# A change to a kernel

A Trainium2 kernel in raw Bass. Each change is traced through the code before it is run; then its result is given, and at the end why.

## The inputs

From the reference program:

~~~python
kernel_name = 'mk_xattn_ffn_d2_seqx_r4_0e161b'
~~~

The reference program's inputs, by name, type and shape:

~~~text
x: float32 [16, 128, 256]
ctx_1024: float32 [16, 128, 256]
mask_Bx1x1xS2_ik0: int32 [16, 1, 1, 128]
L0_xattn_Wq: float32 [256, 256]
L0_xattn_bq: float32 [256]
L0_xattn_Wk: float32 [256, 256]
L0_xattn_bk: float32 [256]
L0_xattn_Wv: float32 [256, 256]
L0_xattn_bv: float32 [256]
L0_xattn_gamma: float32 [256]
L0_xattn_beta: float32 [256]
L0_ffn_Wr: float32 [8, 256]
L0_ffn_br: float32 [8]
L0_ffn_Wl1: float32 [8, 256, 1024]
L0_ffn_bl1: float32 [8, 1024]
L0_ffn_Wl2: float32 [8, 512, 256]
L0_ffn_bl2: float32 [8, 256]
L0_ffn_biases_N: float32 [8]
L1_xattn_Wq: float32 [256, 1024]
L1_xattn_Wk: float32 [256, 1024]
L1_xattn_Wv: float32 [256, 1024]
L1_xattn_Wk_ip: float32 [256, 1024]
L1_xattn_Wv_ip: float32 [256, 1024]
L1_xattn_Wk_ap: float32 [256, 1024]
L1_xattn_Wv_ap: float32 [256, 1024]
L1_xattn_Wo: float32 [1024, 256]
L1_xattn_bo: float32 [256]
L1_xattn_rel_k: float32 [33, 64]
L1_xattn_rel_v: float32 [33, 64]
L1_xattn_alpha: float32 []
L1_xattn_beta: float32 []
L1_ffn_w1: float32 [1024, 256]
L1_ffn_conv_w: float32 [1024, 1, 3]
L1_ffn_conv_b: float32 [1024]
L1_ffn_w2: float32 [256, 1024]
~~~

## The kernel

This version passes the check below. Parts that the changes do not touch are left out, as marked.

~~~python
from contextlib import ExitStack
import itertools
import numpy as np
import concourse.bass as bass
from concourse import mybir
F32 = mybir.dt.float32
BF16 = mybir.dt.bfloat16
I32 = mybir.dt.int32
U32 = mybir.dt.uint32
ALU = mybir.AluOpType
ACT = mybir.ActivationFunctionType
X = mybir.AxisListType.X
P = 128
NB = 16
D = 256
KD = D // P
NH = 16
DH0 = D // NH
STRIP = 32
HPT = P // STRIP
# ... lines 21 to 24 left out
EPS = 1e-5
TEXT, IMG = 77, 16
# ... lines 27 to 29 left out
TOPK = 2
# ... lines 31 to 34 left out
class Link:
    def __init__(self, eng, sem, per):
        self.eng, self.sem, self.per, self.n, self.base = eng, sem, per, 0, 0
    def begin(self, b):
        self.base, self.n = b * self.per, 0
    def add(self, ins):
        ins.then_inc(self.sem, 1)
        self.n += 1
        assert self.n <= self.per, self.n
        return self.base + self.n
    def wait(self, count):
        apart(self.eng, self.sem, count)
    def __call__(self, ins):
        self.wait(self.add(ins))
    def end(self):
        assert self.n == self.per, (self.n, self.per)
def since(eng, sem, count):
    if isinstance(count, int) and count <= 0:
        return
    eng.wait_ge(sem, count)
def apart(eng, sem, count):
    if not isinstance(count, int):
        count = eng.to_reg(count)
        eng.wait_ge(sem, 1)
    since(eng, sem, count)
# ... lines 60 to 84 left out
def layer0(nc, t, shared):
    with ExitStack() as ctx:
        early, used = shared["early"], [0]
        def sb(name, shape, dt=F32):
            n = int(np.prod(shape[1:]))
            if dt != F32 or used[0] + n > early.shape[1]:
                return ctx.enter_context(nc.sbuf_tensor(name, shape, dt))
            a = early[:, used[0]:used[0] + n]
            used[0] += n
            if len(shape) == 3:
                a = a.rearrange("p (a b) -> p a b", a=shape[1])
            if len(shape) == 4:
                a = a.rearrange("p (a b c) -> p a b c", a=shape[1], b=shape[2])
            return a
        def ps(name, shape, dt=F32):
            return ctx.enter_context(nc.psum_tensor(name, shape, dt))
        def sem(name):
            shared["semaphores"].append(nc.alloc_semaphore(name=name))
            return shared["semaphores"][-1]
# ... lines 104 to 107 left out
        ident, before, ones = cst("ident"), cst("before"), cst("ones")
# ... lines 109 to 121 left out
        x_in = [sb(f"a_x{p}", [P, D]) for p in range(2)]
# ... lines 123 to 127 left out
        stat = sb("a_stat", [P, 3, 6])
        agg = sb("a_agg", [P, 3, 2])
        rstd = sb("a_rstd", [P, 3, 2])
        xn = [sb(f"a_xn{p}", [P, D]) for p in range(2)]
# ... lines 132 to 135 left out
        soft = [[sb(f"a_soft{p}{h}", [P, HPT // 2, MT0, P]) for h in range(2)] for p in range(2)]
        top = sb("a_top", [P, HPT, MT0])
# ... lines 138 to 164 left out
        last = sb("a_last", [P, 1])
# ... lines 166 to 169 left out
        S = [ps(f"a_S{j}", [P, MT0, P]) for j in range(HPT)]
# ... lines 171 to 177 left out
        s_in = [sem(f"a_in{p}") for p in range(2)]
# ... lines 179 to 189 left out
        l_pool = [sem(f"al_pool{k}") for k in range(3)]
# ... lines 191 to 213 left out
        def there(b):
            return not isinstance(b, int) or 0 <= b < NB
        def rows_of(d, b):
            return d[bass.ds(b, 1)].rearrange("o p d -> (o p) d")
# ... lines 218 to 229 left out
            def load(b, p):
                since(sp, g["xn"], b - 1)
                since(sp, g["keep"], b - 1)
                sp.dma_start(x_in[p][:, :], rows_of(t["x"], b)).then_inc(s_in[p], 16)
                sp.dma_start(mask_in[p][:, :], t["mask"][bass.ds(b, 1)].rearrange("o s -> (o s)").partition_broadcast(P))\
                    .then_inc(s_in[p], 16)
# ... lines 236 to 250 left out
            def steps(b, i, p):
                if there(b + 2):
                    load_context(b + 2, p)
                if there(b + 4):
                    load(b + 4, p)
                if there(b - 2):
                    store(b - 2, p)
                if there(b):
                    load_residual(b, p)
                if there(b):
                    shared["load_experts"](sp, i, p)
# ... lines 262 to 272 left out
            def inverse_std(link, eps, ready, done, b, k):
                apart(pool, ready, b + 1)
                link.begin(b)
                link(nc.gpsimd.tensor_scalar(rstd[:, k, 0:1], agg[:, k, 1:2], eps, None, ALU.add))
                nc.gpsimd.tensor_tensor(rstd[:, k, 1:2], rstd[:, k, 0:1], shared["mhalf"][:, :], ALU.pow).then_inc(done, 1)
# ... lines 278 to 293 left out
            def steps(b, i, p):
                if there(b + 3):
                    std(0, b + 3)
                if there(b - 2):
                    std(1, b - 2)
                    std(2, b - 2)
                if there(b - 1):
                    residual(b - 1, i - 1 + p, 1 - p)
                if there(b - 3):
                    scatter(b - 3, 1 - p)
# ... lines 304 to 307 left out
        def _(act):
# ... lines 309 to 351 left out
            def exp_scores(b):
                act.wait_ge(g["score"], b + 1)
                nc.scalar.activation(escore[:, bass.ds(b, 1), :].rearrange("p o e -> p (o e)"), score[:, :], ACT.Exp,
                                     bias=negmax[:, 0:1]).then_inc(g["esc"], 1)
# ... lines 356 to 387 left out
            def transposes(b, p):
                pe.wait_ge(g["xn"], b + 1)
                since(pe, g["k_sb"], b)
                for c in range(KD):
                    ins = nc.tensor.transpose(M[1][:, c * P:(c + 1) * P], xn[p][:, c * P:(c + 1) * P], ident)
                ins.then_inc(g["t_mm"], 1)
# ... lines 394 to 500 left out
        def _(dve):
            dve.wait_ge(s_const, 16)
            norm, out, pick, place = (Link(dve, s, n) for s, n in
# ... lines 504 to 607 left out
            def list_counts(b):
                place.begin(b)
                dve.wait_ge(g["pos_mm"], b + 1)
                done = place.add(nc.vector.tensor_tensor(at_row[:, :], T[1][:, D + NE:D + 2 * NE], base[:, :], ALU.add))
# ... lines 612 to 633 left out
            def steps(b, i, p):
                front, ahead, behind, lists = there(b + 3), there(b + 1), there(b - 2), there(b - 3)
                if behind:
                    den = denominators(b - 2)
                if front:
                    stats = norm_stats(b + 3, i + 1 + p, 1 - p)
# ... lines 640 to 645 left out
                if behind:
                    rows = out_rows(b - 2, p)
                if there(b):
                    maxima(b, 1)
                if behind:
                    rows = out_stats(rows)
# ... lines 652 to 659 left out
                if behind:
                    rows = rows_scaled(b - 2)
# ... lines 662 to 706 left out
def experts(nc, t, shared):
    with ExitStack() as ctx:
        def sb(name, shape, dt=F32):
            return ctx.enter_context(nc.sbuf_tensor(name, shape, dt))
        def ps(name, shape, dt=F32):
            return ctx.enter_context(nc.psum_tensor(name, shape, dt))
        def sem(name):
            shared["semaphores"].append(nc.alloc_semaphore(name=name))
            return shared["semaphores"][-1]
        a, z = CONST_AT["ident"]
        ident = shared["const"][:, a:z]
        w1, w2, b1, b2 = (shared[n] for n in ("w1", "w2", "b1", "b2"))
        tile_expert, tile_row = shared["tile_expert"], shared["tile_row"]
        rows = [sb(f"b_rows{p}", [P, D]) for p in range(2)]
# ... lines 721 to 738 left out
        s_clear = sem("b_clear")
        s_in = [sem(f"b_in{p}") for p in range(2)]
# ... lines 741 to 753 left out
        def there(n):
            return not isinstance(n, int) or 0 <= n < N_TILES
        block = ctx.enter_context(nc.Block())
        @block.sync
        def _(sp):
            def load(n, p):
                at = tile_row[0:1, n:n + 1] if isinstance(n, int) else tile_row[0:1, bass.ds(n, 1)]
                row = sp.value_load(at, min_val=0, max_val=NE * ROWS_E - P)
                since(sp, g["rt_mm"], n - 1)
                sp.dma_start(rows[p][:, :], t["lists"][bass.ds(row, P)]).then_inc(s_in[p], 16)
# ... lines 764 to 766 left out
            def steps(n, i, p):
                load(n, p)
                if there(n - 3):
                    store(n - 3, 1 - p)
# ... lines 771 to 778 left out
            def steps(n, i, p):
                pool.wait_ge(g["silu"], n + 1)
                pool.wait_ge(g["up"], n + 1)
                nc.gpsimd.tensor_tensor(up[p][:, :], up[p][:, :], gate[p][:, :], ALU.mult).then_inc(g["hid"], 1)
# ... lines 783 to 796 left out
            def steps(n, i, p):
                if there(n + 2):
                    rows_sb(n + 2, i + 1, p)
                act.wait_ge(g["ht_mm"], n + 1)
                since(act, g["y_mm"], n - 1)
                nc.scalar.activation(hidT[p][:, :, :], HT[:, :, :], ACT.Copy).then_inc(g["ht_sb"], 1)
                if there(n + 1):
                    activate(n + 1, 1 - p)
                if isinstance(n, int) and n < 4:
                    shared["load_layer1"](act, slice(2 * n, 2 * n + 2))
                if isinstance(n, int) and n == 3:
                    act.wait_ge(s_zero, 1)
                    for d in t["prob_rows"]:
                        act.dma_start(d, zeros[:, :].unsqueeze(1).to_broadcast([P, NH, BANDW])).then_inc(s_clear, 16)
# ... lines 811 to 818 left out
            def transposes(n, i, p):
                pe.wait_ge(s_in[p], 16 * (i + 1))
                since(pe, g["rt_sb"], n)
                for c in range(KD):
                    ins = nc.tensor.transpose(RT[:, c, :], rows[p][:, c * P:(c + 1) * P], ident)
                ins.then_inc(g["rt_mm"], 1)
# ... lines 825 to 861 left out
        def _(dve):
# ... lines 863 to 879 left out
            def hidden(n, i, p):
# ... lines 881 to 883 left out
                bias = b1[:, bass.ds(e, 1), :].rearrange("p o n -> p (o n)")
# ... lines 885 to 891 left out
            def steps(n, i, p):
                if there(n + 1):
                    hidden(n + 1, i + p, 1 - p)
                e = expert_of(dve, n)
                dve.wait_ge(g["y_mm"], n + 1)
                since(dve, s_out[p], 16 * i)
                nc.vector.tensor_tensor(out[p][:, :], Y[:, :], b2[:, bass.ds(e, 1), :].rearrange("p o n -> p (o n)"), ALU.add)\
                    .then_inc(g["y_sb"], 1)
# ... lines 900 to 903 left out
LEVELS = 127.0
HALF = P // 2
FLOOR = 1e-5
ROUND = 1.5 * 2.0 ** 23
# ... lines 908 to 915 left out
NS = len(STREAMS)
# ... lines 917 to 929 left out
TEXT_TILES = sum(s == 0 for s, _, _ in VALUE_TILES)
# ... lines 931 to 936 stand in the diff
# ... lines 937 to 941 left out
class Turns:
    def __init__(self):
        self.n, self.bank = 0, 0
# ... lines 945 to 947 left out
    def begin(self, b, i, p):
        if not isinstance(b, int) or b == 2 * LOOP_END:
            self.n, self.bank = self.at(i, p), self.at(0, p) % 2
        else:
            assert b in (0, NB - 1) or (self.n == self.at(i, p) and self.bank == self.n % 2), (b, self.n)
    def next(self):
        n, k = self.n, self.bank
        self.n, self.bank = n + 1, 1 - k
        return n, k
def attention1(nc, t, shared):
    with ExitStack() as ctx:
        def sb(name, shape, dt=F32):
            return ctx.enter_context(nc.sbuf_tensor(name, shape, dt))
        def ps(name, shape, dt=F32):
            return ctx.enter_context(nc.psum_tensor(name, shape, dt))
        def sem(name):
            shared["semaphores"].append(nc.alloc_semaphore(name=name))
            return shared["semaphores"][-1]
# ... lines 966 to 969 left out
        ident = cst("ident")
# ... lines 971 to 988 left out
        two = range(2)
        wf, wunit = [weights[f"Wk{s}"].rearrange("p k n -> p (k n)") for s, _ in SHORT], shared["ffn_unit"]
        x_in = [sb(f"c_x{p}", [P, D]) for p in two]
        pick = [sb(f"c_pick{p}", [P, TOPK], I32) for p in two]
        picked = [[sb(f"c_y{p}{k}", [P, D]) for k in range(TOPK)] for p in two]
# ... lines 994 to 999 stand in the diff
        xn = [sb(f"c_xn{p}", [P, D]) for p in two]
# ... lines 1001 to 1006 left out
        bias = [sb(f"c_bias{p}", [P, NH, TEXT]) for p in two]
        soft = [sb(f"c_soft{p}", [P, NH, P]) for p in two]
# ... lines 1009 to 1017 left out
        top = sb("c_top", [P, NS, NH])
        total = sb("c_total", [P, NS, NH])
        share = sb("c_share", [P, NS, NH])
# ... lines 1021 to 1025 left out
        S = ps("c_S", [P, NH, P])
        T = [ps(f"c_T{k}", [P, 512]) for k in two]
        O = [ps(f"c_O{h}", [P, MS, P]) for h in two]
        rel_d = [nc.dram_tensor(f"rel_windows{p}", (P, NH, RELW), F32, kind="Internal").ap() for p in two]
        prob_d = t["prob_rows"]
        short_kd = nc.dram_tensor("short_keys", (P, MT1, NB * NSHORT), F32, kind="Internal").ap()
        value_d = [nc.dram_tensor(f"values{s}", (NB * n, INNER), F32, kind="Internal").ap() for s, n in enumerate(ROWS_OF)]
# ... lines 1033 to 1043 left out
        s_clear = sem("c_clear")
# ... lines 1045 to 1051 left out
        s_in = [sem(f"c_in{p}") for p in two]
        s_pick = [sem(f"c_picked{p}") for p in two]
        s_relout = [sem(f"c_relout{h}") for h in two]
        s_relin = [sem(f"c_relin{p}") for p in two]
# ... lines 1056 to 1064 stand in the diff
             (taps[:, :, :], t["L1_conv_w"].rearrange("(m p) k -> p m k", p=P))]
        W_READY = 16 * len(W)
        def sheared(d, at, step, parts, width):
            part, head, _ = d.ap
# ... lines 1069 to 1077 stand in the diff
                    steps(b, b // 2, b % 2, False, b == NB - 1)
# ... lines 1079 to 1084 stand in the diff
        @block.sync
        def _(sp):
            def load(b, p):
                sp.dma_start(x_in[p][:, :], rows_of(t["x1"], b)).then_inc(s_in[p], 16)
            def load_context(b, p):
                sp.dma_start(cT[:, :, p, :], rows_of(t["ctxT"], b).rearrange("p (c n) -> p c n", c=KD)[:, :, 0:TEXT]).then_inc(s_ctx, 16)
            def load_keys(b, p):
                sp.dma_start(kT[:, :, p, TEXT:P], short_kd[:, :, bass.ds(b * NSHORT, NSHORT)]).then_inc(s_kin, 16)
# ... lines 1093 to 1095 left out
            def rel_in(b, i, p):
                for h in two:
                    apart(sp, s_relout[h], 16 * (b + 1))
                since(sp, g["s_sub"], 2 * (b - 1))
                sp.dma_start(bias[p][:, :, :], sheared(rel_d[p], P - 1, -1, P, TEXT)).then_inc(s_relin[p], 16)
            def prob_out(b, i, p):
                apart(sp, g["soft"], 2 * b + 2)
                since(sp, s_pin[p], 16 * i)
                sp.dma_start(prob_d[p][:, :, MAXREL:MAXREL + TEXT], soft[p][:, :, 0:TEXT]).then_inc(s_pout[p], 16)
            def band_in(b, i, p):
                sp.wait_ge(s_pout[p], 16 * (i + 1))
                sp.dma_start(band[p][:, :, 0:NSTEP - 1], sheared(prob_d[p], 1, 1, P, NSTEP - 1)).then_inc(s_pin[p], 16)
# ... lines 1108 to 1113 stand in the diff
                load(p, p)
# ... lines 1115 to 1120 left out
            sp.wait_ge(g["x2"], 1)
            load(2, 0)
# ... lines 1123 to 1140 left out
            def steps(b, i, p, first, last):
# ... lines 1142 to 1144 left out
                if p == 1 and there(b + 1):
                    apart(sp, g["s_mm"], 2 * b + 2)
                    for q in two:
                        load_keys(b + 1 + q, q)
                if not first and there(b + 1):
                    apart(sp, g["pv_mm"], 4 * b)
                    load_values(b + 1, 1 - p)
                if p == 1 and there(b + 3):
                    apart(sp, g["filled"], Turns.at(i, 1) + TO_KEYS)
# ... lines 1154 to 1165 stand in the diff
        @block.gpsimd
        def _(pool):
            lk = Link(pool, l_pool, 1)
            def gather(b, p):
                apart(pool, g["x2"], b - 1)
                apart(pool, g["pick"], b + 1)
                for k in range(TOPK):
                    nc.gpsimd.indirect_dma_start(picked[p][k][:, :], None, t["expert_out"],
                                                 bass.IndirectOffsetOnAxis(pick[p][:, k:k + 1], 0)).then_inc(s_pick[p], 16)
            def inverse_std(b, p):
                apart(pool, g["var"], b + 1)
                lk.begin(b)
                lk(nc.gpsimd.tensor_scalar(rstd[p][:, 0:1], agg[p][:, 1:2], EPS, None, ALU.add))
                nc.gpsimd.tensor_tensor(rstd[p][:, 1:2], rstd[p][:, 0:1], shared["mhalf"][:, :], ALU.pow).then_inc(g["rstd"], 1)
# ... lines 1180 to 1182 left out
                nc.gpsimd.tensor_tensor(x2b[p][:, :], x2[p][:, :], bo[:, :], ALU.add).then_inc(g["x2b"], 1)
            def normalise(b, p, h):
                hs = slice(h * HS, (h + 1) * HS)
                pool.wait_ge(g["share"], 2 * b + h + 1)
                for s, (a, z) in enumerate(STREAMS):
                    ins = nc.gpsimd.tensor_tensor(soft[p][:, hs, a:z], soft[p][:, hs, a:z],
                                                  share[:, s, hs].unsqueeze(2).to_broadcast([P, HS, z - a]), ALU.mult)
                ins.then_inc(g["soft"], 1)
            def tails(b, p):
                pool.wait_ge(g["soft"], 2 * b + 2)
# ... lines 1193 to 1200 stand in the diff
                nc.gpsimd.memset(steps_of[n][:, :], 0.0).then_inc(s_clear, 1)
            inverse_std(0, 0)
            gather(2, 0)
            inverse_std(1, 1)
            pool.wait_ge(s_w, W_READY)
            for m in range(MH):
                for k in range(3):
                    nc.gpsimd.tensor_scalar(shared["tap"][:, m, k, :], cst("halves"), taps[:, m, k:k + 1], None, ALU.mult)
            pool.wait_ge(s_folded, 3)
            residual(0, 0)
            def steps(b, i, p, first, last):
                if there(b + 2):
# ... lines 1213 to 1218 stand in the diff
                if there(b + 1):
                    residual(b + 1, 1 - p)
            by_batch(steps)(pool)
        @block.scalar
        def _(act):
            turns = Turns()
            def empty(dst, view, **kw):
                n, k = turns.next()
                act.wait_ge(g["filled"], n + 1)
# ... lines 1228 to 1263 left out
            def rows():
# ... lines 1265 to 1278 left out
            def exps(b, p, h):
                act.wait_ge(g["s_sub"], 2 * b + h + 1)
                hs = slice(h * HS, (h + 1) * HS)
                nc.scalar.activation(soft[p][:, hs, :], soft[p][:, hs, :], ACT.Exp).then_inc(g["s_exp"], 1)
            def bands():
                empty(bandT[:, :, :], parts(BT))
            def attended(b):
                since(act, g["y_mm"], b)
                for h in two:
                    act.wait_ge(g["pv_mm"], 4 * b + 2 * h + 2)
                    nc.scalar.activation(attT[:, h * MS:(h + 1) * MS, :], O[h][:, :, :], ACT.Copy).then_inc(g["o_sb"], 1)
            def probs(k):
# ... lines 1291 to 1297 stand in the diff
                rows()
# ... lines 1299 to 1301 left out
            assert turns.n == TURNS_AHEAD - 4
# ... lines 1303 to 1308 stand in the diff
                attended(b)
            def steps(b, i, p, first, last):
                turns.begin(b, i, p)
                if not first:
                    behind(b - 1)
                if p == 1 and there(b + 2):
                    projected(kT, PAIR_TILES[:2])
# ... lines 1316 to 1321 stand in the diff
                    rows()
                if p == 0 or not there(b + 2):
                    for h in two:
# ... lines 1325 to 1330 stand in the diff
            bands()
        @block.tensor
        def _(pe):
            pe.wait_ge(shared["s_layer1"], 16 * len(L1_EARLY))
            turns = Turns()
            def turn():
                n, k = turns.next()
                since(pe, g["emptied"], n - 1)
# ... lines 1339 to 1341 left out
            def transposes(parts):
                n, bank = turn()
                for j, part in enumerate(parts):
                    ins = nc.tensor.transpose(bank[0:part.shape[1], j * P:(j + 1) * P], part, ident)
                ins.then_inc(g["filled"], 1)
                return n
# ... lines 1348 to 1367 left out
            def rows(b, p):
# ... lines 1369 to 1493 left out
        def _(dve):
            front = Link(dve, l_front, 2)
# ... lines 1496 to 1501 left out
            def rows(b, i, p):
# ... lines 1503 to 1544 left out
            def shares(b, p, h):
# ... lines 1546 to 1553 left out
                nc.vector.tensor_tensor(share[:, :, hs], share[:, :, hs], coef[:, :, hs], ALU.mult).then_inc(g["share"], 1)
                sum_l.end()
            def ends(b, p):
                dve.wait_ge(g["tails"], b + 1)
                nc.vector.tensor_reduce(band[p][:, :, NSTEP - 1], far[:, :, :], X, ALU.add).then_inc(g["bandv"], 1)
            def output(b, i, p):
                dve.wait_ge(g["y_mm"], b + 1)
                dve.wait_ge(g["x2b"], b + 1)
# ... lines 1562 to 1567 stand in the diff
            pick_rows(2, 1, 0)
            rows(1, 0, 1)
# ... lines 1570 to 1576 stand in the diff
                    ins = nc.vector.tensor_scalar(steps_of[n][r, a * NSTEP:(a + 1) * NSTEP], relT[n][r, 1:NREL], relT[n][r, 0:1], None,
                                                  ALU.subtract)
                ins.then_inc(s_steps, 1)
            nc.vector.tensor_copy(first_v[:, :], relT["v"][:, 0:1].to_broadcast([P, P])).then_inc(s_steps, 1)
            dve.wait_ge(s_ffn, 32)
            for k in two:
                nc.vector.tensor_reduce(wsum[:, k:k + 1], wf[k], X, ALU.add, apply_absolute_value=True).then_inc(s_sums, 1)
# ... lines 1584 to 1601 left out
            def steps(b, i, p, first, last):
                if there(b + 3):
# ... lines 1604 to 1617 stand in the diff
            ends(NB - 1, 1)
            output(NB - 1, NPAIR - 1, 1)
def feed_forward(nc, t, shared, out):
    with ExitStack() as ctx:
        def sb(name, shape, dt=F32):
            return ctx.enter_context(nc.sbuf_tensor(name, shape, dt))
        def ps(name, shape, dt=F32):
            return ctx.enter_context(nc.psum_tensor(name, shape, dt))
        def sem(name):
            shared["semaphores"].append(nc.alloc_semaphore(name=name))
            return shared["semaphores"][-1]
# ... lines 1629 to 1632 left out
        ident = cst("ident")
        two = range(2)
        wunit, tap = shared["ffn_unit"], shared["tap"]
        w1, w2 = (w.rearrange("p (k n) -> p k n", k=k) for w, k in zip(shared["ffn"], (KD, MH)))
        ident_b = sb("d_ident", [P, P], BF16)
# ... lines 1638 to 1643 stand in the diff
        rstd = sb("d_rstd", [P, 3])
# ... lines 1645 to 1652 stand in the diff
        hp = [sb(f"d_hp{p}", [P, MH, P + 2]) for p in two]
        act_h = [sb(f"d_act{p}", [P, MH // 2, P, 2]) for p in two]
        whole = sb("d_whole", [P, MH, P])
        top = sb("d_top", [P, P])
        peak2, unit2, inv2 = sb("d_peak2", [P, 1]), sb("d_unit2", [P, 1]), sb("d_inv2", [P, 1])
# ... lines 1658 to 1663 left out
        R = ps("d_R", [P, 4, P])
        XT, (R1, R2, TT) = R[:, 0, :].bitcast(BF16), (R[:, k, :] for k in range(1, 4))
        s_w = sem("d_weights")
# ... lines 1667 to 1690 stand in the diff
            return [(half * 2 + u + cross * MH // 2, cross, CV[half * 2 + cross][:, u * P:(u + 1) * P]) for u in two for cross in two]
        block = ctx.enter_context(nc.Block())
# ... lines 1693 to 1711 stand in the diff
                    store(b - 1, 1 - p)
# ... lines 1713 to 1716 left out
        def _(pool):
            lk = Link(pool, l_pool, 2)
            def inverse_std(b):
                since(pool, g["xn"], b)
                apart(pool, g["var"], b + 1)
                lk.begin(b)
# ... lines 1723 to 1732 stand in the diff
                nc.gpsimd.memset(hp[p][:, :, 0:1], 0.0).then_inc(s_pad, 1)
                nc.gpsimd.memset(hp[p][:, :, P + 1:P + 2], 0.0).then_inc(s_pad, 1)
# ... lines 1735 to 1751 stand in the diff
                nc.scalar.activation(rnd[:, :], xn[:, :], ACT.Identity, bias=round_up[:, 0:1], scale=inv1[:, 0:1]).then_inc(g["rnd"], 1)
            def rows_sb(b):
                act.wait_ge(g["row1_mm"], b + 1)
                since(act, g["h_mm"], b)
                nc.scalar.activation(xiT[:, :, :], XT.rearrange("p (k n) -> p k n", k=KD), ACT.Copy).then_inc(g["xt_sb"], 1)
            def steps_sb(b):
                act.wait_ge(g["row1_mm"], b + 1)
# ... lines 1759 to 1770 left out
            def whole_columns(b, p):
                act.wait_ge(g["scaled"], b + 1)
                since(act, g["gi"], b)
                nc.scalar.activation(whole[:, :, :].rearrange("p (a u) n -> p a u n", u=2),
                                     act_h[p][:, :, :, :].rearrange("p a n u -> p a u n"), ACT.Identity, bias=round_up[:, 0:1]).then_inc(g["rounded"], 1)
            def steps(b, i, p):
                if there(b):
                    activate(b, p, 1)
                if there(b - 1):
                    whole_columns(b - 1, 1 - p)
# ... lines 1781 to 1805 stand in the diff
                for m in range(MH):
                    for c in range(KD):
                        ins = nc.tensor.matmul(H[:, m, :], w1[:, c, m * P:(m + 1) * P], xiT[:, c, :], start=(c == 0), stop=(c == KD - 1))
                ins.then_inc(g["h_mm"], 1)
            def convolve(b, p, half):
                if half == 0:
                    pe.wait_ge(g["h"], b + 1)
                apart(pe, g["silu"], 2 * (b - 1) + half + 1)
# ... lines 1814 to 1825 left out
                nc.tensor.transpose(TT, top[:, :], ident).then_inc(g["tt_mm"], 1)
            def scales(b):
                pe.wait_ge(g["inv2"], b + 1)
                nc.tensor.matmul(R2, inv2[:, 0:1].to_broadcast([P, P]), ident, start=True, stop=True).then_inc(g["row2_mm"], 1)
# ... lines 1830 to 1835 left out
            def steps(b, i, p):
                if there(b + 1):
                    convolve(b + 1, 1 - p, 0)
                if there(b):
                    highest(b)
                if there(b + 2):
                    hidden(b + 2)
                if there(b - 1):
                    output(b - 1)
                if there(b):
                    scales(b)
# ... lines 1847 to 1878 stand in the diff
                since(dve, g["cv_mm"], 2 * (b - 1))
                nc.vector.tensor_tensor(hp[p][:, :, 1:P + 1], H[:, :, :], row1[:, :].unsqueeze(1).to_broadcast([P, MH, P]), ALU.mult)\
                    .then_inc(g["h"], 1)
            def highest(b, p):
                dve.wait_ge(g["silu"], 2 * b + 2)
                since(dve, g["tt_mm"], b)
                nc.vector.tensor_reduce(top[:, :], act_h[p][:, :, :, :].rearrange("p a n u -> p n a u"), mybir.AxisListType.XY, ALU.max, apply_absolute_value=True)\
                    .then_inc(g["top"], 1)
# ... lines 1887 to 1891 left out
                nc.vector.tensor_scalar(unit2[:, :], peak2[:, :], FLOOR, 1.0 / LEVELS, ALU.max, ALU.mult).then_inc(g["unit2"], 1)
# ... lines 1893 to 1895 left out
            def scaled(b, p):
# ... lines 1897 to 1912 left out
            def steps(b, i, p):
# ... lines 1914 to 1917 left out
                if there(b):
# ... lines 1919 to 1936 stand in the diff
    feed_forward(nc, t, shared, out)
# ... lines 1938 to 1941 left out
def build(nc, t, out, phases="ABC"):
    with ExitStack() as ctx:
        def sb(name, shape, dt=F32):
            return ctx.enter_context(nc.sbuf_tensor(name, shape, dt))
        shared = {
            "const": sb("const", [P, CONST_W]),
            "mhalf": sb("mhalf", [P, 1]),
# ... lines 1949 to 1957 left out
            "s_experts": ctx.enter_context(nc.semaphore("s_experts")),
            "s_layer1": ctx.enter_context(nc.semaphore("s_layer1")),
# ... lines 1960 to 1965 left out
        def load_layer1(eng, part):
            for name, dst in list(weights.items())[part]:
                eng.dma_start(dst, t["L1_" + name].rearrange("(k p) n -> p k n", p=P)).then_inc(shared["s_layer1"], 16)
        shared["load_layer1"] = load_layer1
        shared["b2"] = shared["early"][:, len(L1_EARLY) * size:].rearrange("p (e d) -> p e d", e=NE)
        t["lists"] = nc.dram_tensor("expert_lists", (NE * ROWS_E, D), F32, kind="Internal").ap()
# ... lines 1972 to 1977 stand in the diff
                shared[name] = moe.enter_context(nc.sbuf_tensor("moe_" + name, shape, F32))
            def load_experts(eng, e, half):
                s = shared["s_experts"]
                def one(a):
                    return a[bass.ds(e, 1)]
                rows = slice(half * P, (half + 1) * P)
                eng.dma_start(shared["w1"][:, bass.ds(e, 1), half, :], one(t["L0_Wl1"])[:, rows].rearrange("e p n -> p e n")).then_inc(s, 16)
# ... lines 1985 to 1987 left out
                if half == 0:
                    eng.dma_start(shared["b1"][:, bass.ds(e, 1), :], one(t["L0_bl1"]).partition_broadcast(P)).then_inc(s, 16)
# ... lines 1990 to 1994 left out
# ... lines 1995 to 2000 stand in the diff
# ... lines 2001 to 2052 left out
~~~

## The check

Each version is built for the chip and then run in the instruction-level simulator with its race detector on. The run must end, and the outputs must be finite and agree with the reference within bounds. A version can fail by a data race, a semaphore race, a deadlock, NaN or inf, wrong values, a read of memory that it has not written, or a refusal by the build. The simulator fills memory that was never written with NaN and refuses most reads of bytes that still belong to an earlier tile.

## Change 1, to the kernel above

~~~diff
--- before.py
+++ after.py
@@ -931,6 +931,7 @@
 FIRST_TILES = TEXT_TILES + 2
 PAIR_TILES = [(m, m + 2) for m in range(0, MT1, 2)]
 LOOP_END = NPAIR - 2
+AHEAD = NB - 2
 BEHIND_TURNS = 4 + 1
 AHEAD_TURNS = 1 + 2 + 2
 EVEN_TURNS = BEHIND_TURNS + AHEAD_TURNS
@@ -994,6 +995,11 @@
         x2 = [sb(f"c_x2{p}", [P, D]) for p in two]
         x2b = [sb(f"c_x2b{p}", [P, D]) for p in two]
         x3 = [sb(f"c_x3{p}", [P, D]) for p in two]
+        stat3, agg3, rstd3 = sb("c_stat3", [P, 6]), sb("c_agg3", [P, 2]), sb("c_rstd3", [P, 3])
+        xn3, rnd3 = sb("c_xn3", [P, D]), sb("c_rnd3", [P, D])
+        peak3, inv3, round_up = (sb(f"c_{n}", [P, 1]) for n in ("peak3", "inv3", "round"))
+        packed = [sb(f"c_packed{p}", [P, D], BF16) for p in two]
+        units3 = shared["units"]
         stat = [sb(f"c_stat{p}", [P, 6]) for p in two]
         agg = [sb(f"c_agg{p}", [P, 2]) for p in two]
         rstd = [sb(f"c_rstd{p}", [P, 2]) for p in two]
@@ -1056,9 +1062,10 @@
         s_pout = [sem(f"c_pout{p}") for p in two]
         s_pin = [sem(f"c_pin{p}") for p in two]
         s_x3 = [sem(f"c_x3out{p}") for p in two]
-        names = "filled emptied pick x2 var rstd xn x2b s_mm s_sub s_exp share soft tails bandv pv_mm o_sb y_mm x3"
+        s_packed = [sem(f"c_packed_out{p}") for p in two]
+        names = "filled emptied pick x2 var rstd xn x2b s_mm s_sub s_exp share soft tails bandv pv_mm o_sb y_mm x3 var3 rstd3 xn3 inv3 rnd3 packed"
         g = {n: sem("c_" + n) for n in names.split()}
-        l_front, l_sum, l_pool = (sem("cl_" + n) for n in "front sum pool".split())
+        l_front, l_sum, l_pool, l_norm3, l_unit3, l_pool3 = (sem("cl_" + n) for n in "front sum pool norm3 unit3 pool3".split())
         l_softs = [sem(f"cl_soft{h}") for h in range(2)]
         W = [(relT["k"][:, :], t["L1_relk"]), (relT["v"][:, :], t["L1_relv"]), (bo[:, :], t["L1_bo"].partition_broadcast(P)),
              (alphas[:, :], t["L1_alphas"].partition_broadcast(P)),
@@ -1069,9 +1076,9 @@
             return bass.AP(d.tensor, d.offset + at, [[part[0] + step, parts], [head[0], NH], [1, width]])
         def by_batch(steps):
             def run(eng):
-                for b in range(2):
-                    steps(b, 0, b, b == 0, False)
-                with eng.Fori(1, LOOP_END) as i:
+                for b in range(4):
+                    steps(b, b // 2, b % 2, b == 0, False)
+                with eng.Fori(2, LOOP_END) as i:
                     for p in range(2):
                         steps(i * 2 + p, i, p, False, False)
                 for b in range(2 * LOOP_END, NB):
@@ -1079,6 +1086,8 @@
             return run
         def there(b):
             return not isinstance(b, int) or b < NB
+        def back(b):
+            return not isinstance(b, int) or b >= 0
         def rows_of(d, b):
             return d[bass.ds(b, 1)].rearrange("o p d -> (o p) d")
         block = ctx.enter_context(nc.Block())
@@ -1108,6 +1117,9 @@
             def store(b, p):
                 sp.wait_ge(g["x3"], b + 1)
                 sp.dma_start(rows_of(t["x3"], b), x3[p][:, :]).then_inc(s_x3[p], 16)
+            def packed_out(b, i, p):
+                sp.wait_ge(g["packed"], b + 1)
+                sp.dma_start(rows_of(t["packed"], b), packed[p][:, :]).then_inc(s_packed[p], 16)
             for s, n in SHORT:
                 sp.dma_start(short_c[s], t[f"short_ctxT{s}"].rearrange("p (c n) -> p c n", c=KD)).then_inc(s_short, 16)
             for p in two:
@@ -1154,12 +1166,17 @@
                     for q in two:
                         load_context(b + 3 + q, q)
                 prob_out(b, i, p)
+                if back(b - 2):
+                    packed_out(b - 2, i - 1, p)
                 if not first:
                     store(b - 1, 1 - p)
                 band_in(b, i, p)
                 if there(b + 2):
                     rel_in(b + 2, i + 1, p)
             by_batch(steps)(sp)
+            for p in two:
+                sp.wait_ge(s_packed[p], 16 * (AHEAD // 2))
+                sp.dma_start(shared["packed"][p][:, :], rows_of(t["packed"], p)).then_inc(shared["s_packed"][p], 16)
             store(NB - 1, 1)
             for p in two:
                 sp.wait_ge(s_x3[p], 16 * (NB // 2))
@@ -1193,8 +1210,17 @@
                 since(pool, g["bandv"], b)
                 nc.gpsimd.tensor_tensor(far[:, :, :], soft[p][:, :, 0:TEXT],
                                         cst("behind_band").unsqueeze(1).to_broadcast([P, NH, TEXT]), ALU.mult).then_inc(g["tails"], 1)
+            lk3 = Link(pool, l_pool3, 2)
+            def next_std(b):
+                apart(pool, g["xn3"], b)
+                apart(pool, g["var3"], b + 1)
+                lk3.begin(b)
+                lk3(nc.gpsimd.tensor_scalar(rstd3[:, 0:1], agg3[:, 1:2], EPS, None, ALU.add))
+                lk3(nc.gpsimd.tensor_tensor(rstd3[:, 1:2], rstd3[:, 0:1], shared["mhalf"][:, :], ALU.pow))
+                nc.gpsimd.tensor_scalar(rstd3[:, 2:3], agg3[:, 0:1], rstd3[:, 1:2], -1.0, ALU.mult, ALU.mult).then_inc(g["rstd3"], 1)
             for p in two:
                 gather(p, p)
+            nc.gpsimd.memset(round_up[:, :], ROUND).then_inc(s_clear, 1)
             for h in two:
                 nc.gpsimd.memset(relw[h][:, :, 0:REL_LO + 1], 0.0).then_inc(s_clear, 1)
             for n in "kv":
@@ -1213,6 +1239,8 @@
                     inverse_std(b + 2, p)
                 if there(b + 3):
                     gather(b + 3, 1 - p)
+                if back(b - 2):
+                    next_std(b - 2)
                 for h in range(2):
                     normalise(b, p, h)
                 tails(b, p)
@@ -1291,7 +1319,7 @@
                 empty(pT[k % 2][:, :, :], parts(4))
             short_keys()
             values(range(TEXT_TILES))
-            act.wait_ge(s_clear, 4)
+            act.wait_ge(s_clear, 5)
             act.wait_ge(s_w, W_READY)
             nc.scalar.activation(tanhs[:, :], alphas[:, :], ACT.Tanh).then_inc(s_setup, 1)
             for q in two:
@@ -1303,6 +1331,14 @@
             projected(kT, PAIR_TILES)
             for out in s_kout[0] + s_kout[1]:
                 act.wait_ge(out, 16 * (MT1 // 2))
+            def next_normal(b, p):
+                act.wait_ge(g["rstd3"], b + 1)
+                since(act, g["rnd3"], b)
+                nc.scalar.activation(xn3[:, :], x3[p][:, :], ACT.Identity, bias=rstd3[:, 2:3], scale=rstd3[:, 1:2]).then_inc(g["xn3"], 1)
+            def next_whole(b):
+                act.wait_ge(g["inv3"], b + 1)
+                since(act, g["packed"], b)
+                nc.scalar.activation(rnd3[:, :], xn3[:, :], ACT.Identity, bias=round_up[:, 0:1], scale=inv3[:, 0:1]).then_inc(g["rnd3"], 1)
             def behind(b):
                 for k in range(4):
                     probs(k)
@@ -1316,6 +1352,8 @@
                     exps(b, p, 0)
                     projected(kT, PAIR_TILES[2:])
                     exps(b, p, 1)
+                if back(b - 2):
+                    next_normal(b - 2, p)
                 if not first:
                     bands()
                 if there(b + 2):
@@ -1325,6 +1363,9 @@
                         exps(b, p, h)
                 if there(b + 2):
                     queries(p)
+                if back(b - 2):
+                    next_whole(b - 2)
+                if there(b + 2):
                     windows(b + 2, i + 1, p)
             by_batch(steps)(act)
             behind(NB - 1)
@@ -1562,6 +1603,25 @@
                 since(dve, s_x3[p], 16 * i)
                 y = O[0][:, 0:KD, :].rearrange("p k n -> p (k n)")
                 nc.vector.tensor_tensor(x3[p][:, :], y, x2b[p][:, :], ALU.add).then_inc(g["x3"], 1)
+            norm3, unit3_l = Link(dve, l_norm3, 1), Link(dve, l_unit3, 2)
+            def next_stats(b, p):
+                norm3.begin(b)
+                since(dve, g["rstd3"], b)
+                dve.wait_ge(g["x3"], b + 1)
+                norm3(nc.vector.bn_stats(stat3[:, :], x3[p][:, :]))
+                nc.vector.bn_aggr(agg3[:, :], stat3[:, :]).then_inc(g["var3"], 1)
+            def next_units(b):
+                unit3_l.begin(b)
+                dve.wait_ge(g["xn3"], b + 1)
+                unit3_l(nc.vector.tensor_reduce(peak3[:, :], xn3[:, :], X, ALU.max, apply_absolute_value=True))
+                unit = units3[:, bass.ds(b, 1)]
+                unit3_l(nc.vector.tensor_scalar(unit, peak3[:, :], FLOOR, 1.0 / LEVELS, ALU.max, ALU.mult))
+                since(dve, g["rnd3"], b)
+                nc.vector.reciprocal(inv3[:, :], unit).then_inc(g["inv3"], 1)
+            def next_whole(b, i, p):
+                dve.wait_ge(g["rnd3"], b + 1)
+                since(dve, s_packed[p], 16 * i)
+                nc.vector.tensor_scalar(packed[p][:, :], rnd3[:, :], -ROUND, LEVELS, ALU.add, ALU.min).then_inc(g["packed"], 1)
             for p in two:
                 pick_rows(p, 0, p)
             rows(0, 0, 0)
@@ -1570,7 +1630,7 @@
             for p in two:
                 rows_normal(p, p)
             dve.wait_ge(s_w, W_READY)
-            dve.wait_ge(s_clear, 4)
+            dve.wait_ge(s_clear, 5)
             for n in "kv":
                 for a in two:
                     r = slice(a * DH1, (a + 1) * DH1)
@@ -1604,14 +1664,20 @@
                     pick_rows(b + 3, i + 1 + p, 1 - p)
                 if there(b + 2):
                     rows(b + 2, i + 1, p)
+                if back(b - 2):
+                    next_stats(b - 2, p)
                 if not first:
                     ends(b - 1, 1 - p)
                 less_max(b, i, p, 0)
                 if there(b + 2):
                     rows_normal(b + 2, p)
                 less_max(b, i, p, 1)
+                if back(b - 2):
+                    next_units(b - 2)
                 for h in range(2):
                     shares(b, p, h)
+                if back(b - 2):
+                    next_whole(b - 2, i - 1, p)
                 if not first:
                     output(b - 1, i - 1 + p, 1 - p)
             by_batch(steps)(dve)
@@ -1638,6 +1704,8 @@
         cbias = sb("d_cbias", [P, MH])
         round_up = sb("d_round", [P, 1])
         x_in = [sb(f"d_x{p}", [P, D]) for p in two]
+        packed, s_in = shared["packed"], shared["s_packed"]
+        packed_last = [sb(f"d_packed{p}", [P, D], BF16) for p in two]
         x_res = [sb(f"d_xr{p}", [P, D]) for p in two]
         stat = sb("d_stat", [P, 6])
         agg = sb("d_agg", [P, 2])
@@ -1645,8 +1713,8 @@
         xn = sb("d_xn", [P, D])
         peak1, inv1 = sb("d_peak1", [P, 1]), sb("d_inv1", [P, 1])
         unit1 = [sb(f"d_unit1{p}", [P, 1]) for p in two]
+        unit_last = [sb(f"d_unit_last{p}", [P, 1]) for p in two]
         rnd = sb("d_rnd", [P, D])
-        xi = [sb(f"d_xi{p}", [P, D], BF16) for p in two]
         xiT = sb("d_xiT", [P, KD, P], BF16)
         row1 = sb("d_row1", [P, P])
         row2 = sb("d_row2", [P, P])
@@ -1667,24 +1735,26 @@
         s_pad = sem("d_pad")
         s_id = sem("d_id")
         l_norm, l_in, l_out, l_pool = (sem("dl_" + n) for n in "norm in out pool".split())
-        s_in = [sem(f"d_in{p}") for p in two]
+        s_last = sem("d_last_in")
         s_res = [sem(f"d_res{p}") for p in two]
         s_out = [sem(f"d_out{p}") for p in two]
-        names = ("var rstd xn inv1 rnd xi xt_mm xt_sb row1_mm row1_sb h_mm h cv_mm silu top tt_mm unit2 inv2 row2_mm row2_sb scaled rounded "
+        names = ("unit1 var rstd xn inv1 rnd xi xt_mm xt_sb row1_mm row1_sb h_mm h cv_mm silu top tt_mm unit2 inv2 row2_mm row2_sb scaled rounded "
                  "gi step y_mm y")
         g = {n: sem("d_" + n) for n in names.split()}
         def by_batch(steps):
             def run(eng):
-                for b in range(-5, 4):
+                for b in range(-3, 4):
                     steps(b, b // 2, b % 2)
-                with eng.Fori(2, NB // 2 - 3) as i:
+                with eng.Fori(2, NB // 2 - 4) as i:
                     for p in range(2):
                         steps(i * 2 + p, i, p)
-                for b in range(NB - 6, NB + 1):
+                for b in range(NB - 8, NB + 1):
                     steps(b, b // 2, b % 2)
             return run
         def there(b):
             return not isinstance(b, int) or 0 <= b < NB
+        def last(k):
+            return isinstance(k, int) and 0 <= k < NB - AHEAD
         def rows_of(d, b):
             return d[bass.ds(b, 1)].rearrange("o p d -> (o p) d")
         def tiles_of(half):
@@ -1693,19 +1763,20 @@
         @block.sync
         def _(sp):
             def load(b, p):
-                since(sp, g["xn"], b - 1)
-                sp.dma_start(x_in[p][:, :], rows_of(t["x3"], b)).then_inc(s_in[p], 16)
+                since(sp, g["row1_mm"], b - 1)
+                sp.dma_start(packed[p][:, :], rows_of(t["packed"], b)).then_inc(s_in[p], 16)
             def load_residual(b, p):
                 since(sp, g["y"], b - 1)
                 sp.dma_start(x_res[p][:, :], rows_of(t["x3"], b)).then_inc(s_res[p], 16)
             def store(b, p):
                 sp.wait_ge(g["y"], b + 1)
                 sp.dma_start(rows_of(out, b), res[p][:, :]).then_inc(s_out[p], 16)
-            load(0, 0)
             sp.dma_start(cbias[:, :], t["L1_conv_b"]).then_inc(s_w, 16)
+            for k in two:
+                sp.dma_start(x_in[k][:, :], rows_of(t["x3"], AHEAD + k)).then_inc(s_last, 16)
             def steps(b, i, p):
-                if there(b + 6):
-                    load(b + 6, p)
+                if not isinstance(b, int) or 2 <= b + 5 < AHEAD:
+                    load(b + 5, 1 - p)
                 if there(b):
                     load_residual(b, p)
                 if there(b - 1):
@@ -1723,10 +1794,15 @@
                 lk(nc.gpsimd.tensor_scalar(rstd[:, 0:1], agg[:, 1:2], EPS, None, ALU.add))
                 lk(nc.gpsimd.tensor_tensor(rstd[:, 1:2], rstd[:, 0:1], shared["mhalf"][:, :], ALU.pow))
                 nc.gpsimd.tensor_scalar(rstd[:, 2:3], agg[:, 0:1], rstd[:, 1:2], -1.0, ALU.mult, ALU.mult).then_inc(g["rstd"], 1)
+            def unit_in(b, p):
+                apart(pool, g["row1_mm"], b - 1)
+                nc.gpsimd.tensor_copy(unit1[p][:, :], shared["units"][:, bass.ds(b, 1)]).then_inc(g["unit1"], 1)
             def output_step(b, p):
                 since(pool, g["y"], b - 1)
                 apart(pool, g["unit2"], b + 1)
                 nc.gpsimd.tensor_scalar(step[p][:, :], unit2[:, :], wunit[:, 1:2], None, ALU.mult).then_inc(g["step"], 1)
+            for p in two:
+                unit_in(p, p)
             nc.gpsimd.tensor_copy(ident_b[:, :], ident).then_inc(s_id, 1)
             nc.gpsimd.memset(round_up[:, :], ROUND).then_inc(s_pad, 1)
             for p in two:
@@ -1735,17 +1811,19 @@
             def steps(b, i, p):
                 if there(b):
                     output_step(b, p)
-                if there(b + 5):
-                    inverse_std(b + 5)
+                if not isinstance(b, int) or 2 <= b + 5 < AHEAD:
+                    unit_in(b + 5, 1 - p)
+                if last(b):
+                    inverse_std(b)
             by_batch(steps)(pool)
         @block.scalar
         def _(act):
             act.wait_ge(s_w, 16)
             act.wait_ge(s_pad, 5)
-            def normal(b, p):
+            def normal(b):
                 act.wait_ge(g["rstd"], b + 1)
                 since(act, g["rnd"], b)
-                nc.scalar.activation(xn[:, :], x_in[p][:, :], ACT.Identity, bias=rstd[:, 2:3], scale=rstd[:, 1:2]).then_inc(g["xn"], 1)
+                nc.scalar.activation(xn[:, :], x_in[b][:, :], ACT.Identity, bias=rstd[:, 2:3], scale=rstd[:, 1:2]).then_inc(g["xn"], 1)
             def whole_rows(b):
                 act.wait_ge(g["inv1"], b + 1)
                 since(act, g["xi"], b)
@@ -1781,25 +1859,32 @@
                 if there(b + 2):
                     rows_sb(b + 2)
                     steps_sb(b + 2)
-                if there(b + 3):
-                    whole_rows(b + 3)
+                if last(b - 2):
+                    whole_rows(b - 2)
                 if there(b + 1):
                     activate(b + 1, 1 - p, 0)
                 if there(b):
                     scales_sb(b)
-                if there(b + 4):
-                    normal(b + 4, p)
+                if last(b - 1):
+                    normal(b - 1)
             by_batch(steps)(act)
         @block.tensor
         def _(pe):
             pe.wait_ge(s_id, 1)
-            def transposes(b, p):
-                pe.wait_ge(g["xi"], b + 1)
+            def transposes(b, i, p):
+                at_end = isinstance(b, int) and b >= AHEAD
+                rows = packed_last[p] if at_end else packed[p]
+                if at_end:
+                    pe.wait_ge(g["xi"], b - AHEAD + 1)
+                else:
+                    pe.wait_ge(s_in[p], 16 * (i + 1))
+                    pe.wait_ge(g["unit1"], b + 1)
+                unit = unit_last[p] if at_end else unit1[p]
                 since(pe, g["row2_sb"], b - 2)
                 for c in range(KD):
-                    ins = nc.tensor.transpose(XT[:, c * P:(c + 1) * P], xi[p][:, c * P:(c + 1) * P], ident_b[:, :])
+                    ins = nc.tensor.transpose(XT[:, c * P:(c + 1) * P], rows[:, c * P:(c + 1) * P], ident_b[:, :])
                 ins.then_inc(g["xt_mm"], 1)
-                nc.tensor.matmul(R1, unit1[p][:, 0:1].to_broadcast([P, P]), ident, start=True, stop=True).then_inc(g["row1_mm"], 1)
+                nc.tensor.matmul(R1, unit[:, 0:1].to_broadcast([P, P]), ident, start=True, stop=True).then_inc(g["row1_mm"], 1)
             def hidden(b):
                 pe.wait_ge(g["xt_sb"], b + 1)
                 since(pe, g["h"], b)
@@ -1847,32 +1932,30 @@
                 if there(b + 1):
                     convolve(b + 1, 1 - p, 1)
                 if there(b + 3):
-                    transposes(b + 3, 1 - p)
+                    transposes(b + 3, i + 1 + p, 1 - p)
             by_batch(steps)(pe)
         @block.vector
         def _(dve):
             norm_l, in_l, out_l = Link(dve, l_norm, 1), Link(dve, l_in, 2), Link(dve, l_out, 1)
-            def stats(b, i, p):
-                norm_l.begin(b)
-                since(dve, g["var"], b)
-                dve.wait_ge(s_in[p], 16 * (i + 1))
-                return norm_l.add(nc.vector.bn_stats(stat[:, :], x_in[p][:, :]))
-            def variance(b, done):
-                since(dve, g["rstd"], b)
+            def stats(k):
+                norm_l.begin(k)
+                since(dve, g["var"], k)
+                dve.wait_ge(s_last, 32)
+                return norm_l.add(nc.vector.bn_stats(stat[:, :], x_in[k][:, :]))
+            def variance(k, done):
+                since(dve, g["rstd"], k)
                 norm_l.wait(done)
                 nc.vector.bn_aggr(agg[:, :], stat[:, :]).then_inc(g["var"], 1)
-            def units(b, p):
-                in_l.begin(b)
-                dve.wait_ge(g["xn"], b + 1)
+            def units(k):
+                in_l.begin(k)
+                dve.wait_ge(g["xn"], k + 1)
                 in_l(nc.vector.tensor_reduce(peak1[:, :], xn[:, :], X, ALU.max, apply_absolute_value=True))
-                since(dve, g["row1_mm"], b - 1)
-                in_l(nc.vector.tensor_scalar(unit1[p][:, :], peak1[:, :], FLOOR, 1.0 / LEVELS, ALU.max, ALU.mult))
-                since(dve, g["rnd"], b)
-                nc.vector.reciprocal(inv1[:, :], unit1[p][:, :]).then_inc(g["inv1"], 1)
-            def whole_rows(b, p):
-                dve.wait_ge(g["rnd"], b + 1)
-                since(dve, g["xt_mm"], b - 1)
-                nc.vector.tensor_scalar(xi[p][:, :], rnd[:, :], -ROUND, LEVELS, ALU.add, ALU.min).then_inc(g["xi"], 1)
+                in_l(nc.vector.tensor_scalar(unit_last[k][:, :], peak1[:, :], FLOOR, 1.0 / LEVELS, ALU.max, ALU.mult))
+                since(dve, g["rnd"], k)
+                nc.vector.reciprocal(inv1[:, :], unit_last[k][:, :]).then_inc(g["inv1"], 1)
+            def whole_rows(k):
+                dve.wait_ge(g["rnd"], k + 1)
+                nc.vector.tensor_scalar(packed_last[k][:, :], rnd[:, :], -ROUND, LEVELS, ALU.add, ALU.min).then_inc(g["xi"], 1)
             def hidden(b, p):
                 dve.wait_ge(g["h_mm"], b + 1)
                 dve.wait_ge(g["row1_sb"], b + 1)
@@ -1919,18 +2002,18 @@
                     scales(b, p)
                 if there(b + 2):
                     hidden(b + 2, p)
-                if there(b + 5):
-                    done = stats(b + 5, i + 2 + p, 1 - p)
+                if last(b):
+                    done = stats(b)
                 if there(b):
                     scaled(b, p)
-                if there(b + 3):
-                    whole_rows(b + 3, 1 - p)
+                if last(b - 2):
+                    whole_rows(b - 2)
                 if there(b - 1):
                     output(b - 1, i - 1 + p, 1 - p)
-                if there(b + 5):
-                    variance(b + 5, done)
-                if there(b + 4):
-                    units(b + 4, p)
+                if last(b):
+                    variance(b, done)
+                if last(b - 1):
+                    units(b - 1)
             by_batch(steps)(dve)
 def layer1(nc, t, shared, out):
     attention1(nc, t, shared)
@@ -1972,6 +2055,7 @@
         t["expert_out"] = nc.dram_tensor("expert_out", (N_TILES * P, D), F32, kind="Internal").ap()
         t["x1"] = nc.dram_tensor("rows_after_attention", (NB, P, D), F32, kind="Internal").ap()
         t["x3"] = nc.dram_tensor("rows_after_attention_1", (NB, P, D), F32, kind="Internal").ap()
+        t["packed"] = nc.dram_tensor("feed_forward_rows", (NB, P, D), BF16, kind="Internal").ap()
         t["prob_rows"] = [nc.dram_tensor(f"prob_rows{p}", (P, NH, BANDW), F32, kind="Internal").ap() for p in range(2)]
         with ExitStack() as moe:
             for name, shape in (("w1", [P, NE, KD, 2 * HE]), ("w2", [P, NE, KH, D]), ("b1", [P, NE, 2 * HE])):
@@ -1995,6 +2079,9 @@
         shared["ffn"] = [sb(f"ffn_w{k}", [P, W_N // P], BF16)[:, :] for k in range(2)]
         shared["tap"] = sb("ffn_tap", [P, MH, 3, HALF])
         shared["ffn_unit"] = sb("ffn_unit", [P, 2])
+        shared["packed"] = [sb(f"ffn_packed{p}", [P, D], BF16) for p in range(2)]
+        shared["units"] = sb("ffn_units", [P, NB])
+        shared["s_packed"] = [ctx.enter_context(nc.semaphore(f"s_ffn_packed{p}")) for p in range(2)]
         layer1(nc, t, shared, out)
 def strip_columns(w):
     a = np.zeros((w.shape[1], NH, STRIP), w.dtype)
~~~

### Trace

1. The hunks in order.
   - `AHEAD = NB - 2` = 14.
   - Attention gains `stat3/agg3/rstd3/xn3/rnd3/peak3/inv3/round_up`, `packed[2]`, `s_packed`, six progress semaphores and three link semaphores.
   - Attention `by_batch` unrolls 0..3, loops i=2..5 (b=4..11), then runs 12..15; `back` is added.
   - SP: `packed_out`, plus two tail loads into `shared["packed"]`. Pool: `next_std`, one memset, `s_clear` 4→5. Act: `next_normal`, `next_whole`. DVE: `next_stats`, `next_units`, `next_whole`.
   - Feed-forward: rows 0..13 arrive packed with units copied by Pool; rows 14, 15 are still normalised there; the loop becomes -3..3, 4..7, 8..16.
   - `build`: DRAM `t["packed"]`, `shared["packed"]`, `units`, `s_packed`.

2. Trip coverage in attention. `back(b - 2)` is true for b=2..15, giving k=0..13, which is 14 batches, 7 per parity. The loop gives k=2..9 with i>=2, so symbolic counts stay positive: `16 * i` with i-1 is 16 at its first trip. `Turns.begin` now also asserts at b=2 and 3. The already passing checks at b=13 and 14 show that ordinary steps advance by exactly `at`'s difference and keep the bank parity; b=1 was already checked. Steps 1 and 2 are ordinary (`first` False), so the assertion holds.

3. Does DVE overwrite `agg3` or `stat3` under a reader? `next_stats(k)` does `since(dve, g["rstd3"], k)`. Pool puts that increment on its last read of `agg3`, and it follows `var3` k, hence the old `bn_aggr`. `norm3` (1 per batch) orders `bn_stats` before `bn_aggr`. `x3[p]` is awaited by `dve.wait_ge(g["x3"], b + 1)`. Closed.

4. `rstd3`: Pool waits `xn3` >= k before writing, so Act's `next_normal(k-1)` has read columns 1 and 2. `lk3` is declared with 2 and used twice, and each call waits on itself. The reads of columns 0 and 1 are therefore ordered.

5. `xn3`, `inv3`, `rnd3`. `next_normal(k)` waits `rnd3` >= k. That count follows Act's read of `xn3` k-1 and, through `inv3`, DVE's reduce of it. The reciprocal waits `rnd3` >= k before replacing `inv3`. Act's `next_whole(k)` waits `packed` >= k, so DVE has read the old `rnd3`. `unit3_l` is 2 per batch with two calls, which orders `peak3`, then the unit column, then the reciprocal. Every reuse has a count.

6. Could `x3[p]` be replaced while Act reads it? Batch b-2 is read by `next_normal` in step b. Batch b is written by `output(b)` in DVE step b+1. In between, DVE's `next_units(b-2)` waits `xn3` >= b-1. For batch 15 the write follows step 15, where `next_units(13)` waited 14. Ordered.

7. `packed[p]`: `next_whole(b - 2, i - 1, p)` waits `s_packed[p]` >= 16(i-1), all earlier stores of that parity. The store waits `packed` >= b-1. One store per semaphore is in flight, so partial DMA increments cannot satisfy a count wrongly; the Trainium skill's DMA page warns of two in flight. The tail wait is 16*7=112, exactly all seven stores.

8. Deadlock in attention step b. DVE reaches `next_stats` on x3 produced in its own step b-1. Pool then does `inverse_std(b+2)`, `gather(b+3)` (its `pick` was issued earlier in DVE's step) and `next_std`. For p=1, except at b=15, Act first runs `exps`, needing both `less_max`, which precede `next_units`; it then runs `next_normal`, releasing `next_units`. For p=0 and at b=15 `next_normal` precedes `exps`, and `rstd3` needs only early DVE work. Act's `next_whole` follows `exps` and `queries`, and `inv3` needs nothing later from Act. DVE's `next_whole` follows `shares`. For b=14 and 15 both `exps` occur before `next_whole` too. PE's step body is left out; nothing printed makes `queries` need `output(b-1)`.

9. SP in attention: `packed_out(b-2)` sits before `store(b-1)`, which already waits for a later DVE instruction. `load_keys` and `load_values` precede it, and `band_in(b)` feeds the next step's `bands`. No circle in the printed lines.

10. `s_clear`: increments are `round_up` 1, `relw` 2, `steps_of` 2, total 5; both printed waiters ask 5. `round_up` is therefore written before Act's first `next_whole`.

11. Hand-over. SP awaited every packed store of the same parity before each tail read, and the later `load`s of rows 2..13 are on that same SP after both waits. `units` columns 0..13 are written before the `inv3` increments that lead to `packed`, and Pool copies columns 0..13 only. The bf16 to bf16 copy has no cast, so SP is allowed.

12. Feed-forward loads. Step b loads b+5: b=-3 loads 2 into `1 - p`=0; loop b=4..7 loads 9..12; b=8 loads 13; b=9 would be 14 and is skipped. `transposes(b + 3, i + 1 + p, 1 - p)`: b=-3, i=-2, p=1 gives batch 0, index 0, wait 16, met by the tail load. b=4 gives batch 7, index 3, wait 64, the fourth odd load. b=10 gives 13, index 6, wait 112. Good.

13. Is the old `packed[p]` still being read when reloaded? `load(k)` waits `row1_mm` >= k-1, the matmul issued after batch k-2's transposes. The Trainium skill's TensorE page says matmuls complete in program order, so those transposes are done. The unit copy waits the same count, and PE waits `unit1` >= b+1.

14. Circle through that wait? SP and Pool step b wait for PE `transposes(b+3)` at the end of PE step b. Those need load b+3 and unit b+3 from step b-2, and `row2_sb` b+1 from Act step b. Pool's `output_step(b)` precedes `unit_in`; residual b-1 was issued in SP step b-1; residual b serves `output(b)` in step b+1. At b=-3, `transposes(0)` needs only the tail load and Pool's preamble. No circle.

15. Rows 14, 15: `last` holds for k=0,1 in integer steps only. DVE `stats`/`variance` at steps 0,1; Pool `inverse_std` at 0,1; Act `normal` and DVE `units` at 1,2; both `whole_rows` at 2,3. At step 1 `variance(1)` waits `rstd` >= 1 from Pool step 0, and `inverse_std(1)` waits `xn` >= 1 from Act step 1. `s_last` is awaited at its full 32. PE waits `xi` >= 1 and 2 for batches 14 and 15, reading `packed_last` and `unit_last`, both complete by then. `done` is assigned under the same condition that uses it.

16. Capacity. Attention grows by about 4 KiB per partition including the shared tiles; semaphores and loop registers also grow. The totals and the release of `shared["semaphores"]` are in left-out lines, so neither sum can be formed. New operands are legal: Pool touches only SBUF, DVE and Act write SBUF.

17. Weighing: no printed access is left unordered and no count is unreachable. The riskiest new access is SP's reload of `packed[p]` under PE's transposes, closed by `since(sp, g["row1_mm"], b - 1)`. The remaining doubt is capacity and the hidden PE body. The forecast is that the version should pass.

Verdict before the run: it passes the check (chance of passing: 82 in 100).

### Result

The version failed with a data race.

~~~text
PsumBankConflict: PSUM bank conflict (core 0): PE WRITE(d_R) and the earlier Activation READ(d_R) both use PSUM bank 7, partitions 0-31, and nothing orders them: the earlier instruction is Activation instruction #1035 and engine PE is only synchronized with Activation instructions through #1034.
Prior Instruction I-9930 : ACT Activation wait:S[d_row1_mm]>=1 out=[dt.float32@d_row1_set:[[128, 128], [1, 128]]] in=[dt.float32@d_R_set+128:[[512, 128], [1, 128]], 0, dt.float32@ffn_unit_set:[[2, 128], [1, 1]], 0] func=ActivationFunctionType.Copy  update:S[d_row1_sb]++1
Current Instruction I-10325 :  PE Matmult wait:S[d_unit1]>=2 out=[dt.bfloat16@d_R_set:[[1024, 128], [1, 128]]] in=[dt.bfloat16@d_ident_set:[[128, 128], [1, 128]], dt.bfloat16@ffn_packed1_set:[[256, 128], [1, 128]]] start_tensor_calc=True stop_tensor_calc=True is_transpose=True tile_size=(128, 128) tile_position=(0, 0) 
~~~

## Trying a fix

The message sets PE's batch 1 transpose, `d_unit1>=2` from `ffn_packed1`, against Activation #1035, `steps_sb(0)`, which waits `d_row1_mm>=1` and reads `d_R` at +128, that is `R1`. `XT` and `R1` share bank 7. PE's `hidden(0)` waits `xt_sb`, raised by `rows_sb(0)` one Activation instruction earlier, so PE knows only #1034. Before the change, `xi` for batch b+3 followed `steps_sb(b + 2)` on Act and `hidden(b + 2)` on DVE. Replacing it by `s_in` and `unit1` removed both orders. The second also guarded the single `row1`: `steps_sb(b)` must not overwrite it before DVE's `hidden(b - 1)` has read it, and no printed wait now says so. A repair must supply both. Waiting `row1_sb` would close only the bank; `h` >= b in `transposes` closes both, since DVE's `hidden(b - 1)` waits `row1_sb` >= b.

~~~diff
--- before.py
+++ after.py
@@ -1881,4 +1881,5 @@
                     pe.wait_ge(g["unit1"], b + 1)
                 unit = unit_last[p] if at_end else unit1[p]
+                since(pe, g["h"], b)
                 since(pe, g["row2_sb"], b - 2)
                 for c in range(KD):
~~~

Every transpose from batch 1 on now follows the previous batch's `R1` read and `row1` read. `TT` is covered by `inv2`, `R2` by `row2_sb`. No circle arises: DVE's `hidden(b + 2)` needs PE's `hidden(b + 2)` and Act's `steps_sb(b + 2)`, both ahead of their step's end, and the old `xi` wait already came after it on DVE. What remains is another order that `xi` gave to a left-out line, or a capacity limit. Chance of passing: 86 in 100.

The patched version passed the check.

The patched version passed, though not on a chip. The wait cures the reported conflict but also holds PE for DVE's `hidden(b - 1)`, as the old `xi` wait did. "removed both orders" is too broad: from batch 3 the kept `row2_sb` wait most likely still orders the bank. "must supply both" is unproven: the body of `steps_sb` is left out and may guard `row1` itself.

## Why change 1 failed

The rule is on the Trainium skill's PSUM page: a TensorE write and a ScalarE read in one bank and quadrant collide even at disjoint columns. The passing kernel kept them apart indirectly, through `pe.wait_ge(g["xi"], b + 1)`: `xi` needed `rnd`, which Act produced only after `steps_sb`. For batches 1 and 2, `since` skips the kept `row2_sb` wait, since its count is not positive. A run on a chip could go wrong whenever the two accesses overlap, with `PSUM_COLLISION` and wrong read data; how often is not known.

The trace in hindsight. No step visited `XT` and `R1` as one bank. Step 13 asked of `transposes` only about the reuse of `packed[p]` and `unit1[p]`, and closed on `row1_mm`. Step 14 listed its waits, `row2_sb` included, but only for a circle. Both took `s_in` and `unit1` as full replacements for the removed wait on `xi`. What else that wait ordered was never asked.

The diff and the kernel above printed the clue: Act's removed `whole_rows(b + 3)` stood after `steps_sb(b + 2)`, and `XT, (R1, R2, TT)` are slices of `R`, 4 × 128 fp32 = 2 KiB.

Step 15 checked rows 14 and 15 only for data. Their `xi` counts come from DVE steps 2 and 3, long before batch 13's `R1` read, so they give no order there; the kept `row2_sb` wait most likely does.

Step 17's "no printed access is left unordered" is false for PE's write to `XT` in batch 1, as the run showed, and by the same waits in batch 2. It also named SP's reload of `packed[p]` as the riskiest new access, and that one was not at fault. The patched version leaves the reload's wait as it was and passes.

To carry over. When a change replaces a producer and drops its wait, list every access that wait ordered through the other engine's program order, and check each PSUM slice that shares a bank with the consumer's output.
